# A change to a kernel

A Trainium2 kernel in Tile for eight cores. Each change is traced through the code before it is run; then its result is given, and at the end why.

## The inputs

From the reference program:

~~~python
kernel_name = 'mk_cond_seq_d2_seqx_r8_6b625c'
~~~

The reference program's inputs, by name, type and shape, before any split over the cores:

~~~text
x: bfloat16 [16, 128, 144]
cond_1152: bfloat16 [16, 144]
L0_cond_Wq: bfloat16 [144, 144]
L0_cond_Wk: bfloat16 [144, 144]
L0_cond_Wv: bfloat16 [144, 144]
L0_cond_Wp: bfloat16 [144, 144]
L0_cond_bp: bfloat16 [144]
L0_cond_W1: bfloat16 [144, 576]
L0_cond_b1: bfloat16 [576]
L0_cond_W2: bfloat16 [576, 144]
L0_cond_b2: bfloat16 [144]
L0_cond_Wa: bfloat16 [144, 864]
L0_cond_ba: bfloat16 [864]
L1_cond_W_qkv: bfloat16 [144, 432]
L1_cond_b_qkv: bfloat16 [432]
L1_cond_W_proj: bfloat16 [144, 144]
L1_cond_b_proj: bfloat16 [144]
L1_cond_W_fc1: bfloat16 [144, 576]
L1_cond_b_fc1: bfloat16 [576]
L1_cond_W_fc2: bfloat16 [576, 144]
L1_cond_b_fc2: bfloat16 [144]
L1_cond_W_ada: bfloat16 [144, 864]
L1_cond_b_ada: bfloat16 [864]
~~~

## The kernel

This version passes the check below.

~~~python
import numpy as np
import ml_dtypes
from concourse import mybir, bass
AF = mybir.ActivationFunctionType
ALU = mybir.AluOpType
AX = mybir.AxisListType
BF = mybir.dt.bfloat16
F32 = mybir.dt.float32
NEG = -1.0e30
def input_shard_spec():
    return {"x": (("core_a", "core_b", "hbm"), None, None),
            "cond_1152": (("core_a", "core_b", "hbm"), None)}
def _consts():
    a = np.zeros((128, 128 * 7), np.float32)
    p = np.arange(128)
    a[p, p] = 1.0
    for i in range(4):
        a[p % 32 == i, 128 * (1 + i):128 * (2 + i)] = -1.0
    q, k = np.meshgrid(p, p, indexing="ij")
    a[:, 640:768] = np.where(k > q, NEG, 0.0)
    a[:, 768:896] = np.where(q > k, NEG, 0.0)
    return a.astype(ml_dtypes.bfloat16)
def kernel(tc, ins, outs):
    nc = tc.nc
    V, S, G, T = nc.vector, nc.scalar, nc.gpsimd, nc.tensor
    out = outs[0]
    with tc.sbuf_pool(name="sb", bufs=1) as sb, \
         tc.psum_pool(name="pr", bufs=1) as pr, tc.psum_pool(name="ps", bufs=6) as ps:
        def st(name, shape, dt=BF):
            return sb.tile(shape, dt, name=name)
        def bank(shape, dt=F32):
            return ps.tile(shape, dt, name="bank", tag="bank")
        cst = nc.inline_tensor(_consts(), "cst")
        x = st("x", [128, 2, 144])
        cT = st("cT", [72, 2, 2])
        C = st("C", [128, 896])
        W = [dict() for _ in range(2)]
        nm = [dict(a="L0_cond_Wa", ba="L0_cond_ba", p="L0_cond_Wp", bp="L0_cond_bp", f1="L0_cond_W1", bf1="L0_cond_b1",
                   f2="L0_cond_W2", bf2="L0_cond_b2"),
              dict(a="L1_cond_W_ada", ba="L1_cond_b_ada", p="L1_cond_W_proj", bp="L1_cond_b_proj", f1="L1_cond_W_fc1",
                   bf1="L1_cond_b_fc1", f2="L1_cond_W_fc2", bf2="L1_cond_b_fc2")]
        for l in range(2):
            W[l]["a"] = st(f"wa{l}", [73, 2, 864])
            W[l]["qkv"] = st(f"wqkv{l}", [73, 2, 432])
            W[l]["p"] = st(f"wp{l}", [73, 2, 144])
            W[l]["f1"] = st(f"wf1{l}", [73, 2, 576])
            W[l]["f2"] = st(f"wf2{l}", [128, 4, 144])
            W[l]["f2t"] = st(f"wf2t{l}", [65, 144])
        def ck(ap):
            return ap.rearrange("(p k) n -> p k n", k=2)
        def row(ap):
            return ap.rearrange("(o n) -> o n", o=1)
        t0 = S.preload_act_table(AF.Exp)
        nc.sync.dma_start(out=cT[:], in_=ins["cond_1152"][:, :].rearrange("b (p k) -> p b k", k=2))
        S.dma_start(out=x[:], in_=ins["x"][:, :, :].rearrange("b t c -> t b c"))
        G.dma_start(out=C[:], in_=cst[:, :])
        nc.sync.dma_start(out=W[0]["a"][0:72], in_=ck(ins["L0_cond_Wa"][:, :]))
        S.dma_start(out=W[0]["a"][72:73, 0, :], in_=row(ins["L0_cond_ba"][:]))
        for i, n in enumerate(("Wq", "Wk", "Wv")):
            nc.sync.dma_start(out=W[0]["qkv"][0:72, :, 144 * i:144 * (i + 1)], in_=ck(ins["L0_cond_" + n][:, :]))
        nc.sync.dma_start(out=W[0]["p"][0:72], in_=ck(ins["L0_cond_Wp"][:, :]))
        def late_loads(l, qkv):
            n = nm[l]
            if qkv:
                nc.sync.dma_start(out=W[l]["a"][0:72], in_=ck(ins[n["a"]][:, :]))
                nc.sync.dma_start(out=W[l]["a"][72:73, 0, :], in_=row(ins[n["ba"]][:]))
                nc.sync.dma_start(out=W[l]["qkv"][0:72], in_=ck(ins["L1_cond_W_qkv"][:, :]))
                nc.sync.dma_start(out=W[l]["qkv"][72:73, 0, :], in_=row(ins["L1_cond_b_qkv"][:]))
                nc.sync.dma_start(out=W[l]["p"][0:72], in_=ck(ins[n["p"]][:, :]))
            nc.sync.dma_start(out=W[l]["p"][72:73, 0, :], in_=row(ins[n["bp"]][:]))
            nc.sync.dma_start(out=W[l]["f1"][0:72, :, 0:576], in_=ck(ins[n["f1"]][:, :]))
            nc.sync.dma_start(out=W[l]["f1"][72:73, 0, 0:576], in_=row(ins[n["bf1"]][:]))
            nc.sync.dma_start(out=W[l]["f2"][:], in_=ins[n["f2"]][0:512, :].rearrange("(k p) n -> p k n", p=128))
            nc.sync.dma_start(out=W[l]["f2t"][0:64], in_=ins[n["f2"]][512:576, :])
            nc.sync.dma_start(out=W[l]["f2t"][64:65], in_=row(ins[n["bf2"]][:]))
        late_loads(0, False)
        late_loads(1, True)
        zz = st("zz", [128, 512])
        V.memset(zz[:], 0.0)
        dm = pr.tile([128, 512], F32, name="dm")
        def warm(n, lhs=None, rhs=None):
            for _ in range(n):
                r = zz[:] if rhs is None else rhs
                T.matmul(dm[:, 0:r.shape[-1]], lhsT=zz[:, 0:128] if lhs is None else lhs, rhs=r, start=True, stop=True,
                         skip_group_check=True)
        sT = st("sT", [73, 2, 2])
        V.memset(sT[64:73], 1.0)
        nhalf = st("nhalf", [128, 1], F32)
        V.memset(nhalf[:], -0.5)
        warm(7)
        sB = [st(f"sB{b}", [73, 2, 128]) for b in range(2)]
        hT, ctxT, Vt, mp, aTt = {}, {}, {}, {}, {}
        qp, kp = [None, None], [None, None]
        for l in range(2):
            qp[l] = st(f"qp{l}", [73, 2, 8, 32])
            kp[l] = st(f"kp{l}", [73, 2, 2, 8, 32])
            for b in range(2):
                for i in range(2):
                    hT[l, i, b] = st(f"hT{l}{i}{b}", [73, 2, 128])
                ctxT[l, b] = st(f"ctxT{l}{b}", [73, 2, 128])
                Vt[l, b] = st(f"V{l}{b}", [128, 16, 10])
                mp[l, b] = st(f"mp{l}{b}", [128, 128])
                aTt[l, b] = st(f"aTt{l}{b}", [65, 128])
        def memsets(l):
            E = V if l == 0 else G
            E.memset(kp[l][:], 0.0)
            E.memset(qp[l][:], 0.0)
            for b in range(2):
                G.memset(hT[l, 0, b][64:73, 0, :], 1.0)
            for b in range(2):
                G.memset(Vt[l, b][:, :, 9:10], 1.0)
                G.memset(mp[l, b][:], 0.0)
            for b in range(2):
                G.memset(ctxT[l, b][64:73, 0, :], 1.0)
                G.memset(hT[l, 1, b][64:73, 0, :], 1.0)
                G.memset(aTt[l, b][64:65, :], 1.0)
        memsets(0)
        ident = C[:, 0:128]
        e = st("ec", [72, 2, 2], F32)
        S.activation(e[:], cT[:], AF.Exp, scale=-1.0)
        V.tensor_scalar(e[:], e[:], 1.0, None, ALU.add)
        V.reciprocal(e[:], e[:])
        V.tensor_tensor(sT[0:72].rearrange("p k b -> p b k"), e[:], cT[:], ALU.mult)
        mods = {}
        Wg = {}
        def setup(l, i):
            wa = W[l]["a"]
            pm = bank([72, 2, 2, 2])
            for a, kind in enumerate((3 * i, 3 * i + 1)):
                for ch in range(2):
                    o = wa[:, :, kind * 144:kind * 144 + 144].rearrange("p k (n c) -> p k c n", c=2)
                    T.matmul(pm[:, a, ch, :], lhsT=o[0:73, 0, ch], rhs=sT[0:73, 0, :], start=True, stop=False)
                    T.matmul(pm[:, a, ch, :], lhsT=o[0:72, 1, ch], rhs=sT[0:72, 1, :], start=False, stop=True)
            m = st(f"mods{l}{i}", [72, 2, 2, 2], F32)
            V.tensor_copy(m[:, 0:1], pm[:, 0:1])
            V.tensor_scalar(m[:, 1:2], pm[:, 1:2], 1.0, None, ALU.add)
            mods[l, i] = m
        def setup_pad(l):
            r = 72 if l == 0 else 73
            w = W[l]["qkv"]
            kv = w[:, :, 144:288].rearrange("p k (g v c) -> p k g v c", g=8, v=2)
            if l == 0:
                V.tensor_copy(qp[l][0:72, :, :, 0:18], w[0:72, :, 0:144].rearrange("p k (g c) -> p k g c", g=8))
                for v in range(2):
                    V.tensor_copy(kp[l][0:72, :, v, :, 9 * v:9 * v + 9], kv[0:72, :, :, v])
                return
            for ch in range(2):
                r = 73 - ch
                G.tensor_copy(qp[l][0:r, ch, :, 0:18], w[0:r, ch, 0:144].rearrange("p (g c) -> p g c", g=8))
                for v in range(2):
                    G.tensor_copy(kp[l][0:r, ch, v, :, 9 * v:9 * v + 9], kv[0:r, ch, :, v])
        def setup_g(l):
            wa = W[l]["a"]
            if l == 0:
                for b in range(2):
                    G.tensor_copy(sB[b][:], sT[:, :, b:b + 1].to_broadcast([73, 2, 128]))
            wa0 = wa[0:73, 0, :].rearrange("p (s k n) -> p s k n", s=2, k=3)[:, :, 2, :]
            wa1 = wa[0:72, 1, :].rearrange("p (s k n) -> p s k n", s=2, k=3)[:, :, 2, :]
            for b in range(2):
                pg = bank([128, 2, 144])
                T.matmul(pg[:], lhsT=sB[b][0:73, 0, :], rhs=wa0, start=True, stop=False)
                T.matmul(pg[:], lhsT=sB[b][0:72, 1, :], rhs=wa1, start=False, stop=True)
                g = st(f"g{l}{b}", [128, 2, 144])
                S.copy(g[:], pg[:])
                wp = st(f"wpg{l}{b}", [73, 2, 144])
                for ch in range(2):
                    r = 73 if ch == 0 else 72
                    G.tensor_tensor(wp[0:r, ch], W[l]["p"][0:r, ch], g[0:r, 0], ALU.mult)
                w2 = st(f"w2g{l}{b}", [128, 4, 144])
                for kk in range(4):
                    G.tensor_tensor(w2[:, kk], W[l]["f2"][:, kk], g[:, 1], ALU.mult)
                w2t = st(f"w2tg{l}{b}", [65, 144])
                G.tensor_tensor(w2t[:], W[l]["f2t"][:], g[0:65, 1], ALU.mult)
                Wg[l, b] = (wp, w2, w2t)
        xr = []
        xrt = pr.tile([128, 2, 144], F32, name="xr")
        for b in range(2):
            xr.append(xrt[:, b, :])
        def ln(l, i, b, src):
            stt = st(f"bs{l}{i}{b}", [128, 6], F32)
            ag = st(f"ag{l}{i}{b}", [128, 2], F32)
            rs = st(f"rs{l}{i}{b}", [128, 1], F32)
            xn = st(f"xn{l}{i}{b}", [128, 144])
            V.bn_stats(stt[:], src)
            V.bn_aggr(ag[:], stt[:])
            G.tensor_scalar(rs[:], ag[:, 1:2], 1e-6, None, ALU.add)
            G.tensor_tensor(rs[:], rs[:], nhalf[:], ALU.pow)
            V.tensor_scalar(xn[:], src, ag[:, 0:1], rs[:], ALU.subtract, ALU.mult)
            pt = bank([72, 2, 128], BF)
            xc = xn[:].rearrange("p (n c) -> p c n", c=2)
            for ch in range(2):
                T.transpose(pt[:, ch, :], xc[:, ch], ident)
            h = hT[l, i, b]
            m = mods[l, i]
            V.tensor_scalar(h[0:72, 0, :], pt[:, 0, :], m[:, 1, 0, b:b + 1], m[:, 0, 0, b:b + 1], ALU.mult, ALU.add)
            S.activation(h[0:72, 1, :], pt[:, 1, :], AF.Identity, scale=m[:, 1, 1, b:b + 1], bias=m[:, 0, 1, b:b + 1])
            return h
        QT, KT = {}, {}
        def qkv(l, b, h):
            r0 = 72 if l == 0 else 73
            qv = qp[l][:].rearrange("p k (g m) c -> p k g (m c)", g=2)
            kv = kp[l][:].rearrange("p k v (g m) c -> p k v g (m c)", g=2)
            qt = st(f"qt{l}{b}", [128, 2, 128])
            kt = st(f"kt{l}{b}", [128, 2, 2, 128])
            pq = bank([128, 2, 128])
            for g in range(2):
                T.matmul(pq[:, g, :], lhsT=qv[0:r0, 0, g], rhs=h[0:r0, 0, :], start=True, stop=False)
                T.matmul(pq[:, g, :], lhsT=qv[0:72, 1, g], rhs=h[0:72, 1, :], start=False, stop=True)
            S.copy(qt[:], pq[:])
            for v in range(2):
                pk = bank([128, 2, 128])
                for g in range(2):
                    T.matmul(pk[:, g, :], lhsT=kv[0:r0, 0, v, g], rhs=h[0:r0, 0, :], start=True, stop=False)
                    T.matmul(pk[:, g, :], lhsT=kv[0:72, 1, v, g], rhs=h[0:72, 1, :], start=False, stop=True)
                (V.tensor_copy if v == 0 else S.copy)(kt[:, v], pk[:])
            QT[l, b], KT[l, b] = qt, kt
        def vproj(l, b, h):
            r0 = 72 if l == 0 else 73
            pv = bank([128, 16, 9])
            T.matmul(pv[:], lhsT=h[0:r0, 0, :], rhs=W[l]["qkv"][0:r0, 0, 288:432], start=True, stop=False)
            T.matmul(pv[:], lhsT=h[0:72, 1, :], rhs=W[l]["qkv"][0:72, 1, 288:432], start=False, stop=True)
            S.copy(Vt[l, b][:, :, 0:9], pv[:])
        def scores(l, b):
            qt, kt = QT[l, b], KT[l, b]
            m = mp[l, b]
            mk = C[:, 640:768].rearrange("p (o k) -> p o k", o=1).to_broadcast([128, 4, 128])
            banks = [bank([128, 4, 128]) for _ in range(4)]
            if l == 0:
                for j in range(4):
                    T.matmul(banks[j][:], lhsT=ident, rhs=mk, start=True, stop=False, skip_group_check=True)
            for i in range(4):
                g, v = i // 2, i % 2
                for j in range(4):
                    p0 = 32 * j
                    T.matmul(banks[j][:, i, :], lhsT=qt[p0:p0 + 18, g, :], rhs=kt[p0:p0 + 18, v, g, :],
                             start=l == 1, stop=True, skip_group_check=True)
            for j in range(4):
                V.tensor_reduce(m[:, 32 * j:32 * j + 4], banks[j][:], axis=AX.X, op=ALU.max)
        PT = {}
        def probs(l, b):
            qt, kt = QT[l, b], KT[l, b]
            mT = st(f"mT{l}{b}", [128, 128])
            for hf in range(2):
                p0 = 64 * hf
                pm = bank([128, 128], BF)
                T.transpose(pm[p0:p0 + 64, :], mp[l, b][:, p0:p0 + 64], ident)
                S.copy(mT[p0:p0 + 64, :], pm[p0:p0 + 64, :])
            pT = st(f"pT{l}{b}", [128, 4, 4, 128])
            mk = C[:, 768:896].rearrange("p (o k) -> p o k", o=1).to_broadcast([128, 4, 128])
            banks = [bank([128, 4, 128]) for _ in range(4)]
            for hf in range(2):
                js = (2 * hf, 2 * hf + 1)
                if l == 0:
                    for j in js:
                        T.matmul(banks[j][:], lhsT=ident, rhs=mk, start=True, stop=False, skip_group_check=True)
                for i in range(4):
                    g, v = i // 2, i % 2
                    for j in js:
                        p0 = 32 * j
                        T.matmul(banks[j][:, i, :], lhsT=kt[p0:p0 + 18, v, g, :], rhs=qt[p0:p0 + 18, g, :],
                                 start=l == 1 and i == 0, stop=False, skip_group_check=True)
                for i in range(4):
                    for j in js:
                        p0 = 32 * j
                        T.matmul(banks[j][:, i, :], lhsT=C[p0:p0 + 4, 128 * (1 + i):128 * (2 + i)], rhs=mT[p0:p0 + 4, :],
                                 start=False, stop=True, skip_group_check=True)
                for j in js:
                    with tc.issue_after(tables[-1].ins):
                        last["exp"] = S.activation(pT[:, j], banks[j][:], AF.Exp, scale=1.0 / 3.0)
            PT[l, b] = pT
        def attn_out(l, b):
            pT = PT[l, b]
            po = bank([128, 16, 10])
            for j in range(4):
                for i in range(4):
                    g, v = i // 2, i % 2
                    hd = g * 8 + j * 2 + v
                    T.matmul(po[:, hd, :], lhsT=pT[:, j, i, :], rhs=Vt[l, b][:, hd, :], start=True, stop=True)
            rc = st(f"rc{l}{b}", [128, 16, 1], F32)
            V.reciprocal(rc[:], po[:, :, 9:10])
            cx = st(f"cx{l}{b}", [128, 16, 9])
            V.tensor_tensor(cx[:], po[:, :, 0:9], rc[:].to_broadcast([128, 16, 9]), ALU.mult)
            pt = bank([72, 2, 128], BF)
            cxf = cx[:].rearrange("p h d -> p (h d)").rearrange("p (n c) -> p c n", c=2)
            for ch in range(2):
                T.transpose(pt[:, ch, :], cxf[:, ch], ident)
            V.tensor_copy(ctxT[l, b][0:72], pt[:])
            wp = Wg[l, b][0]
            T.matmul(xr[b], lhsT=ctxT[l, b][0:73, 0, :], rhs=wp[0:73, 0, :], start=False, stop=False, skip_group_check=True)
            T.matmul(xr[b], lhsT=ctxT[l, b][0:72, 1, :], rhs=wp[0:72, 1, :], start=False, stop=True, skip_group_check=True)
        def mlp(l, b, h):
            fn = AF.Silu if l == 0 else AF.Gelu_apprx_tanh
            w1 = W[l]["f1"]
            p1 = bank([128, 4, 128])
            p2 = bank([64, 128])
            aT = st(f"aT{l}{b}", [128, 4, 128])
            for c in (4, 0, 1, 2, 3):
                o = p1[:, c, :] if c < 4 else p2[:]
                n = 128 if c < 4 else 64
                T.matmul(o, lhsT=w1[0:73, 0, 128 * c:128 * c + n], rhs=h[0:73, 0, :], start=True, stop=False)
                T.matmul(o, lhsT=w1[0:72, 1, 128 * c:128 * c + n], rhs=h[0:72, 1, :], start=False, stop=True)
            with tc.issue_after(tables[-1].ins):
                S.activation(aTt[l, b][0:64, :], p2[:], fn)
                last["act"] = S.activation(aT[:], p1[:], fn)
            _, w2, w2t = Wg[l, b]
            for c in range(4):
                T.matmul(xr[b], lhsT=aT[:, c, :], rhs=w2[:, c, :], start=False, stop=False, skip_group_check=True)
            T.matmul(xr[b], lhsT=aTt[l, b][:], rhs=w2t[:], start=False, stop=True, skip_group_check=True)
        last = {}
        tables = []
        def table(fn, key):
            with tc.issue_after(last[key].ins):
                tables.append(S.preload_act_table(fn))
        tables.append(t0)
        setup(0, 0)
        setup_pad(0)
        T.matmul(xrt[:], lhsT=ident, rhs=x[:], start=True, stop=True, skip_group_check=True)
        for l in range(2):
            hs = [ln(l, 0, b, x[:, b, :] if l == 0 else xr[b]) for b in range(2)]
            for b in range(2):
                qkv(l, b, hs[b])
                scores(l, b)
            for b in range(2):
                vproj(l, b, hs[b])
                probs(l, b)
            table(AF.Silu if l == 0 else AF.Gelu_apprx_tanh, "exp")
            if l == 0:
                setup_g(0)
                setup(0, 1)
                memsets(1)
                setup_pad(1)
            for b in range(2):
                attn_out(l, b)
            hs = [ln(l, 1, b, xr[b]) for b in range(2)]
            if l == 0:
                setup(1, 0)
            for b in range(2):
                mlp(l, b, hs[b])
            if l == 0:
                table(AF.Exp, "act")
                setup_g(1)
                setup(1, 1)
        mine = [st(f"mine{b}", [128, 144]) for b in range(2)]
        every = [st(f"every{b}", [128, 8, 144]) for b in range(2)]
        for b in range(2):
            (V.tensor_copy if b == 0 else S.copy)(mine[b][:], xr[b])
        with tc.collective(replica_groups=[list(range(8))], shared_outs=[e[:] for e in every], sems=2) as cc:
            for b in range(2):
                cc.remote_dma_broadcast_einops(every[b][:], mine[b][:], remote_sem=cc.sems[b], repeat="R p f -> S p R f")
            for b in range(2):
                cc.wait_inc(cc.sems[b], 16, acquire=[every[b][:]])
        ov = out[:, :, :].rearrange("(r b) t c -> b t r c", b=2)
        nc.sync.dma_start(out=ov[0], in_=every[0][:])
        nc.scalar.dma_start(out=ov[1], in_=every[1][:])
~~~

## The check

Each version is built for the chip and then run in the instruction-level simulator with its race detector on. The run must end, and the outputs must be finite and agree with the reference within bounds. A version can fail by a data race, a semaphore race, a deadlock, NaN or inf, wrong values, a read of memory that it has not written, or a refusal by the build. The simulator fills memory that was never written with NaN and refuses most reads of bytes that still belong to an earlier tile. Tile gives a tile its slot at its first write; tiles of one tag take their slots in the order in which the code first writes them, while other ready work may be reordered; a deadlock over slots is found when the kernel is built.

## Change 1, to the kernel above

~~~diff
--- before.py
+++ after.py
@@ -50,7 +50,7 @@
             return ap.rearrange("(p k) n -> p k n", k=2)
         def row(ap):
             return ap.rearrange("(o n) -> o n", o=1)
-        t0 = S.preload_act_table(AF.Exp)
+        S.preload_act_table(AF.Exp)
         nc.sync.dma_start(out=cT[:], in_=ins["cond_1152"][:, :].rearrange("b (p k) -> p b k", k=2))
         S.dma_start(out=x[:], in_=ins["x"][:, :, :].rearrange("b t c -> t b c"))
         G.dma_start(out=C[:], in_=cst[:, :])
@@ -77,17 +77,14 @@
         late_loads(1, True)
         zz = st("zz", [128, 512])
         V.memset(zz[:], 0.0)
-        dm = pr.tile([128, 512], F32, name="dm")
-        def warm(n, lhs=None, rhs=None):
+        def warm(n, cols=512):
+            t = bank([128, 512])
             for _ in range(n):
-                r = zz[:] if rhs is None else rhs
-                T.matmul(dm[:, 0:r.shape[-1]], lhsT=zz[:, 0:128] if lhs is None else lhs, rhs=r, start=True, stop=True,
-                         skip_group_check=True)
+                T.matmul(t[:, 0:cols], lhsT=zz[:, 0:128], rhs=zz[:, 0:cols], start=True, stop=True, skip_group_check=True)
         sT = st("sT", [73, 2, 2])
         V.memset(sT[64:73], 1.0)
         nhalf = st("nhalf", [128, 1], F32)
         V.memset(nhalf[:], -0.5)
-        warm(7)
         sB = [st(f"sB{b}", [73, 2, 128]) for b in range(2)]
         hT, ctxT, Vt, mp, aTt = {}, {}, {}, {}, {}
         qp, kp = [None, None], [None, None]
@@ -101,29 +98,31 @@
                 Vt[l, b] = st(f"V{l}{b}", [128, 16, 10])
                 mp[l, b] = st(f"mp{l}{b}", [128, 128])
                 aTt[l, b] = st(f"aTt{l}{b}", [65, 128])
-        def memsets(l):
+        def memsets(l, part):
             E = V if l == 0 else G
-            E.memset(kp[l][:], 0.0)
-            E.memset(qp[l][:], 0.0)
+            if part == 0:
+                E.memset(kp[l][:], 0.0)
+                E.memset(qp[l][:], 0.0)
+                return
             for b in range(2):
-                G.memset(hT[l, 0, b][64:73, 0, :], 1.0)
-            for b in range(2):
-                G.memset(Vt[l, b][:, :, 9:10], 1.0)
-                G.memset(mp[l, b][:], 0.0)
-            for b in range(2):
-                G.memset(ctxT[l, b][64:73, 0, :], 1.0)
-                G.memset(hT[l, 1, b][64:73, 0, :], 1.0)
-                G.memset(aTt[l, b][64:65, :], 1.0)
-        memsets(0)
+                E.memset(hT[l, 0, b][64:73, 0, :], 1.0)
+                E.memset(Vt[l, b][:, :, 9:10], 1.0)
+                E.memset(mp[l, b][:], 0.0)
+                E.memset(ctxT[l, b][64:73, 0, :], 1.0)
+                E.memset(hT[l, 1, b][64:73, 0, :], 1.0)
+                E.memset(aTt[l, b][64:65, :], 1.0)
         ident = C[:, 0:128]
-        e = st("ec", [72, 2, 2], F32)
-        S.activation(e[:], cT[:], AF.Exp, scale=-1.0)
-        V.tensor_scalar(e[:], e[:], 1.0, None, ALU.add)
-        V.reciprocal(e[:], e[:])
-        V.tensor_tensor(sT[0:72].rearrange("p k b -> p b k"), e[:], cT[:], ALU.mult)
-        mods = {}
-        Wg = {}
-        def setup(l, i):
+        mods, Wg, gt, xr = {}, {}, {}, []
+        for b in range(2):
+            t = pr.tile([128, 144], F32, name=f"xr{b}")
+            xr.append(t)
+        def silu_c():
+            e = st("ec", [72, 2, 2], F32)
+            S.activation(e[:], cT[:], AF.Exp, scale=-1.0)
+            V.tensor_scalar(e[:], e[:], 1.0, None, ALU.add)
+            V.reciprocal(e[:], e[:])
+            V.tensor_tensor(sT[0:72].rearrange("p k b -> p b k"), e[:], cT[:], ALU.mult)
+        def setup_mm(l, i):
             wa = W[l]["a"]
             pm = bank([72, 2, 2, 2])
             for a, kind in enumerate((3 * i, 3 * i + 1)):
@@ -132,218 +131,338 @@
                     T.matmul(pm[:, a, ch, :], lhsT=o[0:73, 0, ch], rhs=sT[0:73, 0, :], start=True, stop=False)
                     T.matmul(pm[:, a, ch, :], lhsT=o[0:72, 1, ch], rhs=sT[0:72, 1, :], start=False, stop=True)
             m = st(f"mods{l}{i}", [72, 2, 2, 2], F32)
-            V.tensor_copy(m[:, 0:1], pm[:, 0:1])
-            V.tensor_scalar(m[:, 1:2], pm[:, 1:2], 1.0, None, ALU.add)
             mods[l, i] = m
-        def setup_pad(l):
-            r = 72 if l == 0 else 73
+            return pm, m
+        def setup(l, i, fast=False):
+            pm, m = setup_mm(l, i)
+            if fast:
+                V.tensor_copy(m[:, 0:1], pm[:, 0:1])
+                V.tensor_scalar(m[:, 1:2], pm[:, 1:2], 1.0, None, ALU.add)
+            else:
+                S.copy(m[:], pm[:])
+                G.tensor_scalar(m[:, 1:2], m[:, 1:2], 1.0, None, ALU.add)
+        def pad_q(l):
+            E, r = (V, 72) if l == 0 else (G, 73)
             w = W[l]["qkv"]
-            kv = w[:, :, 144:288].rearrange("p k (g v c) -> p k g v c", g=8, v=2)
             if l == 0:
                 V.tensor_copy(qp[l][0:72, :, :, 0:18], w[0:72, :, 0:144].rearrange("p k (g c) -> p k g c", g=8))
-                for v in range(2):
-                    V.tensor_copy(kp[l][0:72, :, v, :, 9 * v:9 * v + 9], kv[0:72, :, :, v])
                 return
             for ch in range(2):
                 r = 73 - ch
                 G.tensor_copy(qp[l][0:r, ch, :, 0:18], w[0:r, ch, 0:144].rearrange("p (g c) -> p g c", g=8))
-                for v in range(2):
+        def pad_k(l):
+            kv = W[l]["qkv"][:, :, 144:288].rearrange("p k (g v c) -> p k g v c", g=8, v=2)
+            for v in range(2):
+                if l == 0:
+                    V.tensor_copy(kp[l][0:72, :, v, :, 9 * v:9 * v + 9], kv[0:72, :, :, v])
+                    continue
+                for ch in range(2):
+                    r = 73 - ch
                     G.tensor_copy(kp[l][0:r, ch, v, :, 9 * v:9 * v + 9], kv[0:r, ch, :, v])
-        def setup_g(l):
+        def make_sB():
+            for b in range(2):
+                G.tensor_copy(sB[b][:], sT[:, :, b:b + 1].to_broadcast([73, 2, 128]))
+        def gates(l, b):
             wa = W[l]["a"]
-            if l == 0:
-                for b in range(2):
-                    G.tensor_copy(sB[b][:], sT[:, :, b:b + 1].to_broadcast([73, 2, 128]))
             wa0 = wa[0:73, 0, :].rearrange("p (s k n) -> p s k n", s=2, k=3)[:, :, 2, :]
             wa1 = wa[0:72, 1, :].rearrange("p (s k n) -> p s k n", s=2, k=3)[:, :, 2, :]
-            for b in range(2):
-                pg = bank([128, 2, 144])
-                T.matmul(pg[:], lhsT=sB[b][0:73, 0, :], rhs=wa0, start=True, stop=False)
-                T.matmul(pg[:], lhsT=sB[b][0:72, 1, :], rhs=wa1, start=False, stop=True)
-                g = st(f"g{l}{b}", [128, 2, 144])
-                S.copy(g[:], pg[:])
-                wp = st(f"wpg{l}{b}", [73, 2, 144])
-                for ch in range(2):
-                    r = 73 if ch == 0 else 72
-                    G.tensor_tensor(wp[0:r, ch], W[l]["p"][0:r, ch], g[0:r, 0], ALU.mult)
-                w2 = st(f"w2g{l}{b}", [128, 4, 144])
-                for kk in range(4):
-                    G.tensor_tensor(w2[:, kk], W[l]["f2"][:, kk], g[:, 1], ALU.mult)
-                w2t = st(f"w2tg{l}{b}", [65, 144])
-                G.tensor_tensor(w2t[:], W[l]["f2t"][:], g[0:65, 1], ALU.mult)
-                Wg[l, b] = (wp, w2, w2t)
-        xr = []
-        xrt = pr.tile([128, 2, 144], F32, name="xr")
-        for b in range(2):
-            xr.append(xrt[:, b, :])
-        def ln(l, i, b, src):
+            pg = bank([128, 2, 144])
+            T.matmul(pg[:], lhsT=sB[b][0:73, 0, :], rhs=wa0, start=True, stop=False)
+            T.matmul(pg[:], lhsT=sB[b][0:72, 1, :], rhs=wa1, start=False, stop=True)
+            gt[l, b] = st(f"g{l}{b}", [128, 2, 144])
+            S.copy(gt[l, b][:], pg[:])
+        def fold_p(l, b):
+            g = gt[l, b]
+            wp = st(f"wpg{l}{b}", [73, 2, 144])
+            for ch in range(2):
+                r = 73 - ch
+                G.tensor_tensor(wp[0:r, ch], W[l]["p"][0:r, ch], g[0:r, 0], ALU.mult)
+            Wg[l, b, 0] = wp
+        def fold_2(l, b):
+            g = gt[l, b]
+            w2 = st(f"w2g{l}{b}", [128, 4, 144])
+            for kk in range(4):
+                G.tensor_tensor(w2[:, kk], W[l]["f2"][:, kk], g[:, 1], ALU.mult)
+            w2t = st(f"w2tg{l}{b}", [65, 144])
+            G.tensor_tensor(w2t[:], W[l]["f2t"][:], g[0:65, 1], ALU.mult)
+            Wg[l, b, 1] = (w2, w2t)
+        lnt, QT, KT, PT, SB, TB, MTt, po, cxt, pf, aT = ({} for _ in range(11))
+        def ln_a(l, i, b):
+            src = x[:, b, :] if (l, i) == (0, 0) else xr[b][:]
             stt = st(f"bs{l}{i}{b}", [128, 6], F32)
             ag = st(f"ag{l}{i}{b}", [128, 2], F32)
+            ve = st(f"ve{l}{i}{b}", [128, 1], F32)
             rs = st(f"rs{l}{i}{b}", [128, 1], F32)
-            xn = st(f"xn{l}{i}{b}", [128, 144])
             V.bn_stats(stt[:], src)
             V.bn_aggr(ag[:], stt[:])
-            G.tensor_scalar(rs[:], ag[:, 1:2], 1e-6, None, ALU.add)
-            G.tensor_tensor(rs[:], rs[:], nhalf[:], ALU.pow)
+            V.tensor_scalar(ve[:], ag[:, 1:2], 1e-6, None, ALU.add)
+            G.tensor_tensor(rs[:], ve[:], nhalf[:], ALU.pow)
+            lnt[l, i, b] = (src, ag, rs)
+        def ln_x(l, i, b):
+            src, ag, rs = lnt[l, i, b]
+            xn = st(f"xn{l}{i}{b}", [128, 144])
             V.tensor_scalar(xn[:], src, ag[:, 0:1], rs[:], ALU.subtract, ALU.mult)
-            pt = bank([72, 2, 128], BF)
-            xc = xn[:].rearrange("p (n c) -> p c n", c=2)
+            lnt[l, i, b] = xn
+        def ln_t(l, i, b):
+            xc = lnt[l, i, b][:].rearrange("p (n c) -> p c n", c=2)
+            pts = []
             for ch in range(2):
-                T.transpose(pt[:, ch, :], xc[:, ch], ident)
+                pt = bank([72, 128], BF)
+                T.transpose(pt[:], xc[:, ch], ident)
+                pts.append(pt)
+            lnt[l, i, b] = pts
+        def ln_e(l, i, b):
             h = hT[l, i, b]
             m = mods[l, i]
-            V.tensor_scalar(h[0:72, 0, :], pt[:, 0, :], m[:, 1, 0, b:b + 1], m[:, 0, 0, b:b + 1], ALU.mult, ALU.add)
-            S.activation(h[0:72, 1, :], pt[:, 1, :], AF.Identity, scale=m[:, 1, 1, b:b + 1], bias=m[:, 0, 1, b:b + 1])
-            return h
-        QT, KT = {}, {}
-        def qkv(l, b, h):
+            pt = lnt[l, i, b]
+            V.tensor_scalar(h[0:72, 0, :], pt[0][:], m[:, 1, 0, b:b + 1], m[:, 0, 0, b:b + 1], ALU.mult, ALU.add)
+            S.activation(h[0:72, 1, :], pt[1][:], AF.Identity, scale=m[:, 1, 1, b:b + 1], bias=m[:, 0, 1, b:b + 1])
+        def q_(l, b):
+            h = hT[l, 0, b]
             r0 = 72 if l == 0 else 73
-            qv = qp[l][:].rearrange("p k (g m) c -> p k g (m c)", g=2)
-            kv = kp[l][:].rearrange("p k v (g m) c -> p k v g (m c)", g=2)
-            qt = st(f"qt{l}{b}", [128, 2, 128])
-            kt = st(f"kt{l}{b}", [128, 2, 2, 128])
+            w = qp[l][:].rearrange("p k (g m) c -> p k g (m c)", g=2)
+            QT[l, b] = st(f"qt{l}{b}", [128, 2, 128])
+            KT[l, b] = [st(f"kt{l}{b}{v}", [128, 2, 128]) for v in range(2)]
             pq = bank([128, 2, 128])
             for g in range(2):
-                T.matmul(pq[:, g, :], lhsT=qv[0:r0, 0, g], rhs=h[0:r0, 0, :], start=True, stop=False)
-                T.matmul(pq[:, g, :], lhsT=qv[0:72, 1, g], rhs=h[0:72, 1, :], start=False, stop=True)
-            S.copy(qt[:], pq[:])
-            for v in range(2):
-                pk = bank([128, 2, 128])
-                for g in range(2):
-                    T.matmul(pk[:, g, :], lhsT=kv[0:r0, 0, v, g], rhs=h[0:r0, 0, :], start=True, stop=False)
-                    T.matmul(pk[:, g, :], lhsT=kv[0:72, 1, v, g], rhs=h[0:72, 1, :], start=False, stop=True)
-                (V.tensor_copy if v == 0 else S.copy)(kt[:, v], pk[:])
-            QT[l, b], KT[l, b] = qt, kt
-        def vproj(l, b, h):
+                T.matmul(pq[:, g, :], lhsT=w[0:r0, 0, g], rhs=h[0:r0, 0, :], start=True, stop=False)
+                T.matmul(pq[:, g, :], lhsT=w[0:72, 1, g], rhs=h[0:72, 1, :], start=False, stop=True)
+            S.copy(QT[l, b][:], pq[:])
+        def k_(l, b, v, cp):
+            h = hT[l, 0, b]
+            r0 = 72 if l == 0 else 73
+            w = kp[l][:].rearrange("p k v (g m) c -> p k v g (m c)", g=2)
+            pk = bank([128, 2, 128])
+            for g in range(2):
+                T.matmul(pk[:, g, :], lhsT=w[0:r0, 0, v, g], rhs=h[0:r0, 0, :], start=True, stop=False)
+                T.matmul(pk[:, g, :], lhsT=w[0:72, 1, v, g], rhs=h[0:72, 1, :], start=False, stop=True)
+            cp(KT[l, b][v][:], pk[:])
+        def v_(l, b):
+            h = hT[l, 0, b]
             r0 = 72 if l == 0 else 73
             pv = bank([128, 16, 9])
             T.matmul(pv[:], lhsT=h[0:r0, 0, :], rhs=W[l]["qkv"][0:r0, 0, 288:432], start=True, stop=False)
             T.matmul(pv[:], lhsT=h[0:72, 1, :], rhs=W[l]["qkv"][0:72, 1, 288:432], start=False, stop=True)
             S.copy(Vt[l, b][:, :, 0:9], pv[:])
-        def scores(l, b):
+        mkS = C[:, 640:768].rearrange("p (o k) -> p o k", o=1).to_broadcast([128, 4, 128])
+        mkT = C[:, 768:896].rearrange("p (o k) -> p o k", o=1).to_broadcast([128, 4, 128])
+        def smask(l, b, hf):
+            SB[l, b, hf] = [bank([128, 4, 128]) for _ in range(2)]
+            if l == 0:
+                for t in SB[l, b, hf]:
+                    T.matmul(t[:], lhsT=ident, rhs=mkS, start=True, stop=False, skip_group_check=True)
+        def s_(l, b, hf):
             qt, kt = QT[l, b], KT[l, b]
-            m = mp[l, b]
-            mk = C[:, 640:768].rearrange("p (o k) -> p o k", o=1).to_broadcast([128, 4, 128])
-            banks = [bank([128, 4, 128]) for _ in range(4)]
-            if l == 0:
-                for j in range(4):
-                    T.matmul(banks[j][:], lhsT=ident, rhs=mk, start=True, stop=False, skip_group_check=True)
             for i in range(4):
                 g, v = i // 2, i % 2
-                for j in range(4):
-                    p0 = 32 * j
-                    T.matmul(banks[j][:, i, :], lhsT=qt[p0:p0 + 18, g, :], rhs=kt[p0:p0 + 18, v, g, :],
-                             start=l == 1, stop=True, skip_group_check=True)
-            for j in range(4):
-                V.tensor_reduce(m[:, 32 * j:32 * j + 4], banks[j][:], axis=AX.X, op=ALU.max)
-        PT = {}
-        def probs(l, b):
-            qt, kt = QT[l, b], KT[l, b]
-            mT = st(f"mT{l}{b}", [128, 128])
-            for hf in range(2):
-                p0 = 64 * hf
-                pm = bank([128, 128], BF)
-                T.transpose(pm[p0:p0 + 64, :], mp[l, b][:, p0:p0 + 64], ident)
-                S.copy(mT[p0:p0 + 64, :], pm[p0:p0 + 64, :])
-            pT = st(f"pT{l}{b}", [128, 4, 4, 128])
-            mk = C[:, 768:896].rearrange("p (o k) -> p o k", o=1).to_broadcast([128, 4, 128])
-            banks = [bank([128, 4, 128]) for _ in range(4)]
-            for hf in range(2):
-                js = (2 * hf, 2 * hf + 1)
-                if l == 0:
-                    for j in js:
-                        T.matmul(banks[j][:], lhsT=ident, rhs=mk, start=True, stop=False, skip_group_check=True)
+                for jj in range(2):
+                    p0 = 64 * hf + 32 * jj
+                    T.matmul(SB[l, b, hf][jj][:, i, :], lhsT=qt[p0:p0 + 18, g, :], rhs=kt[v][p0:p0 + 18, g, :],
+                             start=l == 1 and i == 0, stop=True, skip_group_check=True)
+        def mx(l, b, j):
+            V.tensor_reduce(mp[l, b][:, 32 * j:32 * j + 4], SB[l, b, j // 2][j % 2][:], axis=AX.X, op=ALU.max)
+        def mt(l, b, hf, cp):
+            if hf == 0:
+                MTt[l, b] = [st(f"mT{l}{b}{k}", [128, 128]) for k in range(2)]
+            p0 = 64 * hf
+            pm = bank([128, 128], BF)
+            T.transpose(pm[p0:p0 + 64, :], mp[l, b][:, p0:p0 + 64], ident)
+            cp(MTt[l, b][hf][p0:p0 + 64, :], pm[p0:p0 + 64, :])
+        def tmask(l, b, hf):
+            TB[l, b, hf] = [bank([128, 4, 128]) for _ in range(2)]
+            if hf == 0:
+                PT[l, b] = [st(f"pT{l}{b}{j}", [128, 4, 128]) for j in range(4)]
+            if l == 0:
+                for t in TB[l, b, hf]:
+                    T.matmul(t[:], lhsT=ident, rhs=mkT, start=True, stop=False, skip_group_check=True)
+        def t_(l, b, hf):
+            qt, kt, mT = QT[l, b], KT[l, b], MTt[l, b][hf]
+            for i in range(4):
+                g, v = i // 2, i % 2
+                for jj in range(2):
+                    p0 = 64 * hf + 32 * jj
+                    T.matmul(TB[l, b, hf][jj][:, i, :], lhsT=kt[v][p0:p0 + 18, g, :], rhs=qt[p0:p0 + 18, g, :],
+                             start=l == 1 and i == 0, stop=False, skip_group_check=True)
+            for i in range(4):
+                for jj in range(2):
+                    p0 = 64 * hf + 32 * jj
+                    T.matmul(TB[l, b, hf][jj][:, i, :], lhsT=C[p0:p0 + 4, 128 * (1 + i):128 * (2 + i)], rhs=mT[p0:p0 + 4, :],
+                             start=False, stop=True, skip_group_check=True)
+        def ex(l, b, j):
+            S.activation(PT[l, b][j][:], TB[l, b, j // 2][j % 2][:], AF.Exp, scale=1.0 / 3.0)
+        def av(l, b, hf):
+            if hf == 0:
+                po[l, b] = bank([128, 16, 10])
+            for j in (2 * hf, 2 * hf + 1):
                 for i in range(4):
-                    g, v = i // 2, i % 2
-                    for j in js:
-                        p0 = 32 * j
-                        T.matmul(banks[j][:, i, :], lhsT=kt[p0:p0 + 18, v, g, :], rhs=qt[p0:p0 + 18, g, :],
-                                 start=l == 1 and i == 0, stop=False, skip_group_check=True)
-                for i in range(4):
-                    for j in js:
-                        p0 = 32 * j
-                        T.matmul(banks[j][:, i, :], lhsT=C[p0:p0 + 4, 128 * (1 + i):128 * (2 + i)], rhs=mT[p0:p0 + 4, :],
-                                 start=False, stop=True, skip_group_check=True)
-                for j in js:
-                    with tc.issue_after(tables[-1].ins):
-                        last["exp"] = S.activation(pT[:, j], banks[j][:], AF.Exp, scale=1.0 / 3.0)
-            PT[l, b] = pT
-        def attn_out(l, b):
-            pT = PT[l, b]
-            po = bank([128, 16, 10])
-            for j in range(4):
-                for i in range(4):
-                    g, v = i // 2, i % 2
-                    hd = g * 8 + j * 2 + v
-                    T.matmul(po[:, hd, :], lhsT=pT[:, j, i, :], rhs=Vt[l, b][:, hd, :], start=True, stop=True)
+                    hd = (i // 2) * 8 + j * 2 + i % 2
+                    T.matmul(po[l, b][:, hd, :], lhsT=PT[l, b][j][:, i, :], rhs=Vt[l, b][:, hd, :], start=True, stop=True)
+        def rec(l, b):
             rc = st(f"rc{l}{b}", [128, 16, 1], F32)
-            V.reciprocal(rc[:], po[:, :, 9:10])
+            V.reciprocal(rc[:], po[l, b][:, :, 9:10])
+            cxt[l, b] = rc
+        def mul(l, b):
             cx = st(f"cx{l}{b}", [128, 16, 9])
-            V.tensor_tensor(cx[:], po[:, :, 0:9], rc[:].to_broadcast([128, 16, 9]), ALU.mult)
+            V.tensor_tensor(cx[:], po[l, b][:, :, 0:9], cxt[l, b][:].to_broadcast([128, 16, 9]), ALU.mult)
             pt = bank([72, 2, 128], BF)
             cxf = cx[:].rearrange("p h d -> p (h d)").rearrange("p (n c) -> p c n", c=2)
             for ch in range(2):
                 T.transpose(pt[:, ch, :], cxf[:, ch], ident)
-            V.tensor_copy(ctxT[l, b][0:72], pt[:])
-            wp = Wg[l, b][0]
-            T.matmul(xr[b], lhsT=ctxT[l, b][0:73, 0, :], rhs=wp[0:73, 0, :], start=False, stop=False, skip_group_check=True)
-            T.matmul(xr[b], lhsT=ctxT[l, b][0:72, 1, :], rhs=wp[0:72, 1, :], start=False, stop=True, skip_group_check=True)
-        def mlp(l, b, h):
+            cxt[l, b] = pt
+        def proj(l, b):
+            V.tensor_copy(ctxT[l, b][0:72], cxt[l, b][:])
+            wp = Wg[l, b, 0]
+            T.matmul(xr[b][:], lhsT=ctxT[l, b][0:73, 0, :], rhs=wp[0:73, 0, :], start=False, stop=False, skip_group_check=True)
+            T.matmul(xr[b][:], lhsT=ctxT[l, b][0:72, 1, :], rhs=wp[0:72, 1, :], start=False, stop=True, skip_group_check=True)
+        def f1(l, b):
             fn = AF.Silu if l == 0 else AF.Gelu_apprx_tanh
             w1 = W[l]["f1"]
-            p1 = bank([128, 4, 128])
-            p2 = bank([64, 128])
-            aT = st(f"aT{l}{b}", [128, 4, 128])
-            for c in (4, 0, 1, 2, 3):
-                o = p1[:, c, :] if c < 4 else p2[:]
-                n = 128 if c < 4 else 64
-                T.matmul(o, lhsT=w1[0:73, 0, 128 * c:128 * c + n], rhs=h[0:73, 0, :], start=True, stop=False)
-                T.matmul(o, lhsT=w1[0:72, 1, 128 * c:128 * c + n], rhs=h[0:72, 1, :], start=False, stop=True)
-            with tc.issue_after(tables[-1].ins):
-                S.activation(aTt[l, b][0:64, :], p2[:], fn)
-                last["act"] = S.activation(aT[:], p1[:], fn)
-            _, w2, w2t = Wg[l, b]
+            h = hT[l, 1, b]
+            aT[l, b] = [st(f"aT{l}{b}{k}", [128, 2, 128]) for k in range(2)]
+            for k in range(3):
+                p = bank([128, 2, 128]) if k < 2 else bank([64, 1, 128])
+                n = 128 if k < 2 else 64
+                for c in range(2 if k < 2 else 1):
+                    c0 = 256 * k + 128 * c
+                    T.matmul(p[:, c, :], lhsT=w1[0:73, 0, c0:c0 + n], rhs=h[0:73, 0, :], start=True, stop=False)
+                    T.matmul(p[:, c, :], lhsT=w1[0:72, 1, c0:c0 + n], rhs=h[0:72, 1, :], start=False, stop=True)
+                S.activation(aT[l, b][k][:] if k < 2 else aTt[l, b][0:64, :], p[:] if k < 2 else p[:, 0, :], fn)
+        def f2(l, b):
+            w2, w2t = Wg[l, b, 1]
             for c in range(4):
-                T.matmul(xr[b], lhsT=aT[:, c, :], rhs=w2[:, c, :], start=False, stop=False, skip_group_check=True)
-            T.matmul(xr[b], lhsT=aTt[l, b][:], rhs=w2t[:], start=False, stop=True, skip_group_check=True)
-        last = {}
-        tables = []
-        def table(fn, key):
-            with tc.issue_after(last[key].ins):
-                tables.append(S.preload_act_table(fn))
-        tables.append(t0)
-        setup(0, 0)
-        setup_pad(0)
-        T.matmul(xrt[:], lhsT=ident, rhs=x[:], start=True, stop=True, skip_group_check=True)
-        for l in range(2):
-            hs = [ln(l, 0, b, x[:, b, :] if l == 0 else xr[b]) for b in range(2)]
-            for b in range(2):
-                qkv(l, b, hs[b])
-                scores(l, b)
-            for b in range(2):
-                vproj(l, b, hs[b])
-                probs(l, b)
-            table(AF.Silu if l == 0 else AF.Gelu_apprx_tanh, "exp")
-            if l == 0:
-                setup_g(0)
-                setup(0, 1)
-                memsets(1)
-                setup_pad(1)
-            for b in range(2):
-                attn_out(l, b)
-            hs = [ln(l, 1, b, xr[b]) for b in range(2)]
-            if l == 0:
-                setup(1, 0)
-            for b in range(2):
-                mlp(l, b, hs[b])
-            if l == 0:
-                table(AF.Exp, "act")
-                setup_g(1)
-                setup(1, 1)
+                T.matmul(xr[b][:], lhsT=aT[l, b][c // 2][:, c % 2, :], rhs=w2[:, c, :], start=False, stop=False,
+                         skip_group_check=True)
+            T.matmul(xr[b][:], lhsT=aTt[l, b][:], rhs=w2t[:], start=False, stop=True, skip_group_check=True)
+        def x0(b):
+            T.matmul(xr[b][:], lhsT=ident, rhs=x[:, b, :], start=True, stop=True, skip_group_check=True)
+        A, B = 0, 1
+        va, sa = V.tensor_copy, S.copy
+        ET = mybir.EngineType
+        with tc.manual_schedule(engines={ET.PE, ET.DVE, ET.Activation, ET.Pool}):
+            memsets(0, 0)
+            memsets(0, 1)
+            memsets(1, 0)
+            warm(7)
+            silu_c()
+            ln_a(0, 0, A)
+            ln_a(0, 0, B)
+            setup(0, 0, True)
+            ln_x(0, 0, A)
+            pad_q(0)
+            ln_x(0, 0, B)
+            pad_k(0)
+            ln_t(0, 0, A)
+            ln_t(0, 0, B)
+            ln_e(0, 0, A)
+            ln_e(0, 0, B)
+            make_sB()
+            x0(A)
+            x0(B)
+            for l in range(2):
+                q_(l, A)
+                k_(l, A, 0, va)
+                k_(l, A, 1, sa)
+                if l == 0:
+                    q_(l, B)
+                    k_(l, B, 0, va)
+                    k_(l, B, 1, sa)
+                else:
+                    ln_x(1, 0, B)
+                    ln_t(1, 0, B)
+                smask(l, A, 0)
+                s_(l, A, 0)
+                mx(l, A, 0)
+                if l == 1:
+                    ln_e(1, 0, B)
+                mx(l, A, 1)
+                smask(l, A, 1)
+                s_(l, A, 1)
+                if l == 1:
+                    q_(l, B)
+                    k_(l, B, 0, va)
+                    k_(l, B, 1, sa)
+                mx(l, A, 2)
+                mx(l, A, 3)
+                gates(l, A)
+                gates(l, B)
+                fold_p(l, A)
+                fold_p(l, B)
+                fold_2(l, A)
+                fold_2(l, B)
+                setup(l, 1)
+                v_(l, A)
+                v_(l, B)
+                if l == 0:
+                    memsets(1, 1)
+                    pad_q(1)
+                    pad_k(1)
+                mt(l, A, 0, sa)
+                tmask(l, A, 0)
+                t_(l, A, 0)
+                ex(l, A, 0)
+                smask(l, B, 0)
+                s_(l, B, 0)
+                mx(l, B, 0)
+                mx(l, B, 1)
+                mt(l, A, 1, sa)
+                ex(l, A, 1)
+                tmask(l, A, 1)
+                t_(l, A, 1)
+                smask(l, B, 1)
+                s_(l, B, 1)
+                mx(l, B, 2)
+                mx(l, B, 3)
+                ex(l, A, 2)
+                av(l, A, 0)
+                mt(l, B, 0, sa)
+                tmask(l, B, 0)
+                t_(l, B, 0)
+                ex(l, A, 3)
+                ex(l, B, 0)
+                av(l, A, 1)
+                rec(l, A)
+                mt(l, B, 1, va)
+                ex(l, B, 1)
+                tmask(l, B, 1)
+                t_(l, B, 1)
+                mul(l, A)
+                ex(l, B, 2)
+                av(l, B, 0)
+                ex(l, B, 3)
+                S.preload_act_table(AF.Silu if l == 0 else AF.Gelu_apprx_tanh)
+                proj(l, A)
+                ln_a(l, 1, A)
+                av(l, B, 1)
+                rec(l, B)
+                mul(l, B)
+                ln_x(l, 1, A)
+                ln_t(l, 1, A)
+                proj(l, B)
+                ln_e(l, 1, A)
+                ln_a(l, 1, B)
+                f1(l, A)
+                ln_x(l, 1, B)
+                ln_t(l, 1, B)
+                if l == 0:
+                    setup(1, 0)
+                f2(l, A)
+                if l == 0:
+                    ln_a(1, 0, A)
+                ln_e(l, 1, B)
+                f1(l, B)
+                if l == 0:
+                    S.preload_act_table(AF.Exp)
+                    ln_x(1, 0, A)
+                    ln_t(1, 0, A)
+                    f2(l, B)
+                    ln_e(1, 0, A)
+                    ln_a(1, 0, B)
+                else:
+                    f2(l, B)
         mine = [st(f"mine{b}", [128, 144]) for b in range(2)]
         every = [st(f"every{b}", [128, 8, 144]) for b in range(2)]
         for b in range(2):
-            (V.tensor_copy if b == 0 else S.copy)(mine[b][:], xr[b])
+            (V.tensor_copy if b == 0 else S.copy)(mine[b][:], xr[b][:])
         with tc.collective(replica_groups=[list(range(8))], shared_outs=[e[:] for e in every], sems=2) as cc:
             for b in range(2):
                 cc.remote_dma_broadcast_einops(every[b][:], mine[b][:], remote_sem=cc.sems[b], repeat="R p f -> S p R f")
~~~

### Trace

1. The diff in order.
 - `t0` is dropped; the preload of Exp stays.
 - `dm` goes. `warm` writes a `bank` tile.
 - `memsets(l, part)` splits; for layer 0 the ones and `mp` move from Pool to VectorE.
 - `xr` becomes two tiles in `pr`. `silu_c` wraps older inline code; `setup_mm`, `setup(fast)`, `pad_q`, `pad_k`, `make_sB`, `gates`, `fold_p`, `fold_2` split older functions.
 - `ln` becomes `ln_a/x/t/e`, with a new `ve` and two banks per transpose pair.
 - `kt`, `mT`, `pT`, `aT` are split into smaller tiles. Scores, probabilities, attention and MLP are cut into halves.
 - `tables`, `last` and `issue_after` go; one `manual_schedule` over PE, DVE, Activation and Pool holds an explicit order.
 - The copies into `mine` read `xr[b][:]`.

2. PSUM space. `pr` holds `xr0` and `xr1`, 576 bytes each, padded to one bank each: 2 banks. `ps` has 6. The total is 8, the number of banks per partition that the Trainium skill's PSUM page gives. Before, `dm` and `xr` took the same two.

3. Can the six slots of tag `bank` deadlock under a fixed order? A first write blocks for ever only if six older tiles have their last access later in the order. Live counts in code order follow.
 - Prologue: warm 1, then dead; `setup(0,0)` 1, then dead; `ln_t` A and B 4; both `ln_e` bring it to 0.
 - l=0 opening: each `q_` or `k_` takes 1 and frees it; `s_(A,0)` 2, `mx` 0 and 1 to 0; `s_(A,1)` 2, then 0.
 - l=1 opening: `ln_t(1,0,B)` 2; `s_(A,0)` makes 4; `mx` 0 gives 3; `ln_e` gives 1; `mx` 1 gives 0. `s_(A,1)` 2, with `q_`/`k_` of B 3, then 0.
 - Middle: `gates`, `setup`, `v_` one at a time. `t_(A,0)` 2, `ex` 0 leaves 1, `s_(B,0)` 3, `mx` leaves 1, `mt(A,1)` 2 then 1, `ex` 1 gives 0. `t_(A,1)` 2, `s_(B,1)` 4, `mx` 2, `ex` 2 leaves 1, `po` A 2, `mt(B,0)` 3 then 2, `t_(B,0)` 4, two `ex` leave 2, `mt(B,1)` 3 then 2, `ex` 1 leaves 1, `t_(B,1)` 3.
 - End: `mul(A)` reads `po` before writing `pt`, so 3; `ex` 2 leaves 2; `po` B 3; `ex` 3 leaves 2; `proj(A)` 1; `mul(B)` 1; `ln_t(A)` 3; `proj(B)` 2; `ln_e` 0. `f1` frees each tile by its activation. `ln_t(B)` 2, `setup(1,0)` 3, then 2, and `ln_e` 0.
 The peak is 4, below 6.

4. Can the fixed orders of four engines wait on each other? Every consumer appears after its producer in one sequence: `ln_x(0,0,A)` after the Pool `pow` in `ln_a`, `fold_p` after `gates`, `proj` after `fold_p`, `f2` after `fold_2`, and `ln_e(1,0,A)` after `setup(1,0)`. DMA loads are issued before the block and wait on nothing inside it. All edges point backwards, so no cycle forms.

5. Are the written-bits right in `s_`, now `start=l == 1 and i == 0`? For l=1, the i=0 matmul writes 128 partitions, so it clears the bits of the whole bank in four quadrants and sets columns 0 to 127. Matmuls i=1, 2 and 3 find clear bits at 128 to 511 and overwrite. Each `jj` has its own bank. For l=0 the mask matmul covers 512 columns with start, then the scores add. The PSUM page states this overwrite-or-add rule. `t_` follows the same pattern, and its second loop adds at columns already set.

6. Two row tiles in one bank? `jj`=0 uses rows 64hf and `jj`=1 rows 64hf+32, writing `SB[..][0]` and `[1]`: different tiles, different banks. Within one bank, the full-row mask matmul precedes a single row tile's matmuls, all on TensorE, whose matmuls the TensorE page says complete in program order.

7. Are the split tiles fully written before a read? `MTt[hf]` is written only on 64hf to 64hf+63; `t_` reads `p0:p0+4` with p0 = 64hf or 64hf+32. `PT[j]` comes from `ex(j)`: `av(A,0)` follows `ex` 0 and 1, `av(A,1)` follows `ex` 3, and for B `av(B,0)` follows `ex(B,1)` and `av(B,1)` follows `ex(B,3)`. `KT[v]` is written whole by `cp`. `aT[k]` covers hidden units 256k to 256k+255, and `c // 2, c % 2` indexes them back; the tail starts at 512.

8. Rows of ones and zero padding. `memsets(0,1)` precedes every `ln_e` and `mt` of layer 0. `memsets(1,0)` precedes `pad_q(1)`, and `memsets(1,1)` in the l=0 trip precedes `ln_e(1,0,A)`, which then overwrites rows 64 to 71. Row 72 of `wp` chunk 1 stays unwritten, and `proj` reads `[0:72, 1]`.

9. Head indices. `hd = (i // 2) * 8 + j * 2 + i % 2` equals the old formula; j=3, i=3 gives 15. The generator makes 11 dictionaries for 11 names.

10. Does `xr` keep its sum? `x0` starts each separate bank once; every later matmul on it has `start=False`, and no other tile shares those banks. `ln_a(1,0,A)` follows `f2(0,A)`, and `ln_a(1,0,B)` follows `f2(0,B)`, so layer 1 sees the finished residual.

11. Operands and activation tables. `setup` without `fast` evacuates PSUM by `S.copy`, then Pool adds 1.0 in SBUF; Pool never gets a PSUM operand. `ve` is written by VectorE from SBUF `ag`. On ScalarE the order is Exp, all `ex` of the layer, preload of Silu, `f1` twice, preload of Exp, then layer 1 and Gelu. Copy and identity sit in every set by the Trainium skill's ScalarE page.

12. Space in SBUF: the splits keep sizes except a second `mT` per (l, b), 256 bytes each, and `ve`; growth is small.

13. Forecast: no fault was met. The riskiest new access is the first write of a `bank` tile in fixed order; step 3 closes it, with a peak of 4 against `bufs=6`. What remains open is how the builder treats `manual_schedule`, whose body is not printed. A pass is expected.

Verdict before the run: it passes the check (chance of passing: 84 in 100).

### Result

The version passed the check.

## Why change 1 passed

A near version read memory that it had not written, or went out of bounds:

~~~text
concourse.bass_interp.WorkerFailure: Worker process crashed during simulation: 1 (exit code 1), 2 (exit code 1), 3 (exit code 1), 4 (exit code 1), 5 (exit code 1), 6 (exit code 1), 7 (exit code 1), 8 (exit code 1)
Worker 1 raised RuntimeError: Attempt to read data for sbuf tensor qp0_153 (id: 26) accessed memory that's partially uninitialized
(The other workers' errors are in this exception's `raised`, and on stderr.)
~~~

From that version to this one:

~~~diff
--- before.py
+++ after.py
@@ -340,4 +340,5 @@
         ET = mybir.EngineType
         with tc.manual_schedule(engines={ET.PE, ET.DVE, ET.Activation, ET.Pool}):
+            memsets(0, 0)
             memsets(0, 1)
             memsets(1, 0)
~~~

The easiest place to break is the padding of `qp[0]` and `kp[0]`. `pad_q(0)` fills only `0:18` of each 32-column group, yet `q_` loads `w[0:r0, 0, g]`, four whole groups, as stationary columns. Columns 18 to 31, 14 per group, have one other writer: `E.memset(qp[l][:], 0.0)`, now under `part == 0`.

Splitting `memsets` means one call no longer does both parts. The order must hold `memsets(0, 0)` as well as `memsets(0, 1)`, with `memsets(0, 0)` before `pad_q(0)` and `pad_k(0)`, whose data a later memset would erase. This version does so: the memsets and pads of layer 0 are all VectorE work, in that sequence.

The near version lacks exactly `memsets(0, 0)`, and its message names `qp0_153` as partly uninitialized. The reader is likely the first `q_(0, A)`; the message names no instruction. `memsets(1, 0)` stood in both.

For `kp[0]` the zeros carry values too: `pad_k` fills nine columns per `v`, and scores contract over 18, so the other nine must be zero. That fault was not run separately. The rule, every byte that a matmul reads must have been written, comes from the check and the message.

On a chip. No chip run of this version is shown, and a pass in the simulator leaves that open.

The trace in hindsight. The forecast was right. One clause is false: step 1 says that `mT` is split into smaller tiles, but each of the two new `mT` tiles is `[128, 128]`, the old size, as step 12 counts it; nothing else rests on that clause. Step 8 should have decided it: it takes up zero padding and cites `memsets(0,1)`, `memsets(1,0)` and `memsets(1,1)`, but never `memsets(0, 0)`, nor compares the 18 columns written with the 32 read. So the real risk was left open. Step 13 called the `bank` slots the riskiest access; the recount of step 3 confirms a peak of 4 against 6. Step 13's doubt over `manual_schedule` rests on an unprinted body; the pass settles that this order builds and runs in the simulator.

To carry over. When a setup function is split into parts selected by an argument, check that every layer calls every part before the partial writes that rely on it, and compare the columns written with the columns a matmul reads.
